# A change to a kernel

A Trainium2 kernel in raw Bass. Each change is traced through the code before it is run; then its result is given, and at the end why.

## The inputs

From the reference program:

~~~python
kernel_name = 'mk_adaln_ffn_d2_seqx_r4_2b4a86'
~~~

The reference program's inputs, by name, type and shape:

~~~text
x: float32 [2, 1024, 256]
fside_16xSxS_0: float32 [16, 1024, 1024]
cond_64: float32 [2, 64]
mask_BxS_bk0: bool [2, 1024]
L0_cond_g_in: float32 [256]
L0_cond_null_attn_bias: float32 [16]
L0_cond_Wq: float32 [256, 1024]
L0_cond_Wkv: float32 [256, 128]
L0_cond_Wo: float32 [1024, 256]
L0_cond_g_out: float32 [256]
L0_ffn_norm_weight: float32 [256]
L0_ffn_router_weight: float32 [16, 256]
L0_ffn_router_bias: float32 [16]
L0_ffn_fc1_weight: float32 [16, 1024, 256]
L0_ffn_fc1_bias: float32 [16, 1024]
L0_ffn_fc2_weight: float32 [16, 256, 1024]
L0_ffn_fc2_bias: float32 [16, 256]
L1_cond_wt: float32 [8, 256]
L1_cond_wg: float32 [8, 64]
L1_cond_w_gate: float32 [8, 256, 128]
L1_cond_w_up: float32 [8, 256, 128]
L1_cond_w_down: float32 [8, 128, 256]
L1_cond_sw_gate: float32 [256, 256]
L1_cond_sw_up: float32 [256, 256]
L1_cond_sw_down: float32 [256, 256]
L1_ffn_w_router: float32 [256, 8]
L1_ffn_w1: float32 [8, 256, 1024]
L1_ffn_b1: float32 [8, 1024]
L1_ffn_w2: float32 [8, 1024, 256]
L1_ffn_b2: float32 [8, 256]
~~~

## The kernel

This version passes the check below. Parts that the changes do not touch are left out, as marked.

~~~python
from contextlib import ExitStack
import concourse.bass as bass
from concourse import mybir
P = 128
F32 = mybir.dt.float32
I32 = mybir.dt.int32
U32 = mybir.dt.uint32
U8 = mybir.dt.uint8
F32R = mybir.dt.float32r
HIGH = -4096
ALU = mybir.AluOpType
ACT = mybir.ActivationFunctionType
AX = mybir.AxisListType.X
ds = bass.ds
B, N, D = 2, 1024, 256
KD = D // P
T = B * N // P
QT = N // P
H, DH = 16, 64
E0, F0 = 16, 1024
FC = F0 // P
# ... lines 22 to 31 left out
HT = T // HALVES
# ... lines 33 to 38 left out
EPS = 1e-5
# ... lines 40 to 44 left out
def bcast(ap, n):
    return ap.unsqueeze(2).to_broadcast([ap.shape[0], ap.shape[1], n])
def repeat(ap, n):
    return ap.unsqueeze(1).to_broadcast([ap.shape[0], n, ap.shape[1]])
def done(n):
    return n + 1
def moe_kernel(nc, x, bias, cond, condT, mask, g_in, null_bias, wq, wkv, wo, g_out, norm_w, rw, rb,
               w1, b1, w2, b2, wt, wg, wgate, wup, wdown, wdownT, wr, v1, c1, v2, c2, out, upto="end"):
    with ExitStack() as ctx:
        def sem(name):
            return ctx.enter_context(nc.semaphore(name))
        def sb(name, shape, dt=F32, into=ctx):
            return into.enter_context(nc.sbuf_tensor(name, shape, dt))
# ... lines 58 to 61 left out
        def ps(name, shape, into):
            return into.enter_context(nc.psum_tensor(name, shape, F32))
# ... lines 64 to 66 left out
        acc0 = dram("acc0", (B * N, D + 1))
# ... lines 68 to 72 left out
        ones = sb("ones", [P, P])
# ... lines 74 to 81 left out
        w_in = [sem(f"w_in{u}") for u in range(RING)]
        consts_done = sem("consts_done")
        x_in = sem("x_in")
# ... lines 85 to 87 left out
        def load_expert_at(eng, w1t, w2t, e, u):
            eng.dma_start(w1_sb[:, u], w1t[ds(e, 1)].rearrange("a (k p) f -> p (a k) f", p=P)).then_inc(w_in[u], 16)
            eng.dma_start(w2_sb[:, u], w2t[ds(e, 1)].rearrange("a (c p) d -> p (a c) d", p=P)).then_inc(w_in[u], 16)
# ... lines 91 to 104 left out
        lg_all = sb("lg", [P, T + 1, E0], into=mid)
        LT_all = sb("LT", [E0, B * N + P], into=mid)
        lg, LT = lg_all[:, 0:T], LT_all[:, 0:B * N]
        wq_in, wo_in = sem("wq_in"), sem("wo_in")
        att = ctx.enter_context(ExitStack())
        xnT = sb("xnT", [P, KD, B * N], into=att)
        kT = sb("kT", [P, B * N], into=att)
        v_sb = sb("v_sb", [P, T, DH], into=att)
        hide = sb("hide", [P, B * N], into=att)
        window = sb("window", [P, 2 * N - P], into=att)
        wq_sb = sb("wq_sb", [P, KD, H * DH], into=att)
        wo_sb = sb("wo_sb", [P, FC, D], into=att)
        wk2 = sb("wk2", [P, KD, 2, DH], into=att)
# ... lines 118 to 125 stand in the diff
        blockseq = sb("blockseq", [1, B, QT], into=att)
        anylive = sb("anylive", [1, B, QT], into=att)
        startf = sb("startf", [1, B], into=att)
        start = sb("start", [1, B], I32, into=att)
        zrow = sb("zrow", [P, D + 1], into=att)
        go_b = sb("go_b", [P, D], into=att)
        nw_b = sb("nw_b", [P, D], into=att)
        rw_sb = sb("rw_sb", [P, KD, E0], into=att)
# ... lines 134 to 140 stand in the diff
                sp.dma_start(mask8[:], mask.partition_broadcast(P)).then_inc(mask_in, 16)
                sp.dma_start(x_sb[:], x.rearrange("b (t p) d -> p (b t) d", p=P)).then_inc(x_in, 16)
# ... lines 143 to 149 stand in the diff
                sp.dma_start(rw_sb[:], rw).then_inc(att_in, 16)
                sp.dma_start(rb_b[:], rb.partition_broadcast(P)).then_inc(att_in, 16)
                sp.dma_start(go_b[:], g_out.partition_broadcast(P)).then_inc(att_in, 16)
# ... lines 153 to 165 stand in the diff
                pool.wait_ge(pool_step, 1)
                pool.affine_select(out=ident[:], in_=ident[:], compare_op=ALU.not_equal, fill=1.0, base=0,
                                   pattern=[[-1, P]], channel_multiplier=1).then_inc(consts_done, 1)
                pool.memset(ones[:], 1.0).then_inc(consts_done, 1)
                pool.memset(window[:], 0.0).then_inc(pool_step, 1)
                pool.wait_ge(pool_step, 2)
                pool.affine_select(out=window[:], in_=window[:], compare_op=ALU.is_ge, fill=HIDE, base=N - P,
                                   pattern=[[-1, 2 * N - P]], channel_multiplier=1).then_inc(pool_step, 1)
            @block.vector
            def _(dve):
                dve.wait_ge(mask_in, 16)
                dve.tensor_reduce(anylive[:], mask8[0:1, :].rearrange("p (b t k) -> p b t k", b=B, k=P),
                                  AX, ALU.max).then_inc(mask_step, 1)
# ... lines 179 to 182 left out
                dve.tensor_reduce(startf[:], anylive[:], AX, ALU.min).then_inc(mask_step, 1)
                dve.wait_ge(mask_step, 3)
                dve.tensor_scalar(start[:], startf[:], float(QT), None, ALU.add).then_inc(mask_step, 1)
                dve.tensor_scalar(hide[:], mask8[:], 1.0, -HIDE, ALU.subtract, ALU.mult).then_inc(mask_step, 1)
                dve.wait_ge(mask_step, 5)
        def live_tiles(eng, name, on_tile, on_keys=None, after=None):
            nq, nk = eng.alloc_register(name + "_nq"), eng.alloc_register(name + "_nk")
            eng.reg_mov(nq, 0)
            eng.reg_mov(nk, 0)
            with eng.Fori(0, B) as b:
                first = eng.value_load(start[0:1, ds(b, 1)], min_val=0, max_val=QT)
                with eng.If(first < QT):
                    with eng.Fori(first, QT) as qt:
                        if on_tile:
                            on_tile(b, qt, eng.snap(nq))
                        if on_keys:
                            with eng.Fori(first, qt + 1) as kt:
                                on_keys(b, qt, kt, eng.snap(nq), eng.snap(nk))
                                eng.reg_add(nk, nk, 1)
                        if after:
                            after(b, qt, eng.snap(nq), eng.snap(nk))
                        eng.reg_add(nq, nq, 1)
            return nq
        with ExitStack() as ph:
            xrow = sb("xrow", [P, D], into=ph)
# ... lines 208 to 215 stand in the diff
            sc = sb("sc", [P, H, P], into=ph)
            PT = sb("PT", [P, 2, 4, P], into=ph)
            O = sb("O", [P, H, DH], into=ph)
            OT = sb("OT", [P, FC, P], into=ph)
            qT = sb("qT", [P, FC, P], into=ph)
            kblk = sb("kblk", [P, P], into=ph)
            vblk = sb("vblk", [P, DH], into=ph)
            comb = sb("comb", [P, P], into=ph)
            st = sb("st", [P, 8, H], into=ph)
            MAX, LEN, TMAX, NEG, DIF, ALPHA, RS, RL = range(8)
            yr = sb("yr", [P, D], into=ph)
# ... lines 227 to 233 stand in the diff
            pO = ps("pO", [P, 2, 512], ph)
# ... lines 235 to 249 stand in the diff
                return tile.rearrange("p (a i r) k -> p a r i k", a=2, r=2)[:, g // 2, g % 2]
            def heads(g):
                return [8 * (g // 2) + g % 2 + 2 * i for i in range(4)]
            def keys_values_sp(sp):
# ... lines 254 to 259 stand in the diff
                    pool.tensor_copy(xnT[:, :, ds(b * N + qt * P, P)], xcol[:]).then_inc(xn_kept, 1)
                return live_tiles(pool, "pool_kv", tile)
            def keys_values_dve(dve):
                steps = [0]
                def link(ins):
                    steps[0] += 1
# ... lines 266 to 268 left out
                def tile_stats(b, qt, n):
                    t = b * QT + qt
                    dve.bn_stats(stats[:, ds(t, 1)].rearrange("p a s -> p (a s)"),
                                 x_sb[:, ds(t, 1)].rearrange("p a d -> p (a d)")).then_inc(stats_done, 1)
                tiles = live_tiles(dve, "dve_stats", tile_stats)
                dve.wait_ge(stats_done, done(dve.snap(tiles)))
                finish_moments(dve, link)
                link(dve.tensor_scalar(mom[:, TMP], mom[:, VAR], EPS, None, ALU.add))
                dve.wait_ge(rooted, 1)
                link(dve.reciprocal(mom[:, RSTD], mom[:, TMQ]))
                def tile(b, qt, n):
                    t = b * QT + qt
                    dve.wait_ge(xn_t, done(n))
                    dve.tensor_scalar(xrow[:], x_sb[:, ds(t, 1)].rearrange("p a d -> p (a d)"),
# ... lines 283 to 288 stand in the diff
                dve.wait_ge(unseen_kept, 1)
            def keys_values_act(act):
                act.wait_ge(att_in, 16 * ATT_LOADS)
                act.activation(nv2[:], repeat(nv[:], 2), ACT.Copy).then_inc(nv2_ready, 1)
                act.wait_ge(nv2_turned, 1)
# ... lines 294 to 302 stand in the diff
                    for k in range(KD):
                        act.activation(xcol[:, k], pt[:, k * P:(k + 1) * P], ACT.Copy, scale=gcol[:, k:k + 1]).then_inc(xn_col, 1)
                    act.wait_ge(kv_done, n + 1)
                    act.activation(kT[:, ds(b * N + qt * P, P)], pk[:, 0:P], ACT.Copy).then_inc(kv_kept, 1)
                    act.activation(v_sb[:, ds(b * QT + qt, 1)].rearrange("p a d -> p (a d)"), pv[:, 0:DH],
                                   ACT.Copy).then_inc(kv_kept, 1)
                live_tiles(act, "act_kv", tile)
            def keys_values_pe(pe):
                pe.wait_ge(consts_done, 3)
                pe.wait_ge(att_in, 16 * ATT_LOADS)
                pe.wait_ge(nv2_ready, 1)
                pe.transpose(pn[:, 0:P], nv2[:].rearrange("p a d -> p (a d)"), ident[:]).then_inc(nv2_turned, 1)
                pe.wait_ge(nv2_kept, 1)
# ... lines 316 to 318 left out
                ins.then_inc(unseen_done, 1)
                def tile(b, qt, n):
                    pe.wait_ge(xn_row, n + 1)
                    for k in range(KD):
                        ins = pe.transpose(pt[:, k * P:(k + 1) * P], xrow[:, k * P:(k + 1) * P], ident[:])
# ... lines 324 to 327 left out
                    pe.wait_ge(kv_kept, done(2 * n))
                    for k in range(KD):
                        pe.matmul(pk[:, 0:P], wk2[:, k].rearrange("p a d -> p (a d)"), xcol[:, k],
                                  start=(k == 0), stop=(k == KD - 1))
                    for k in range(KD):
                        ins = pe.matmul(pv[:, 0:DH], xcol[:, k], wv[:, k], start=(k == 0), stop=(k == KD - 1))
                    ins.then_inc(kv_done, 1)
                return live_tiles(pe, "pe_kv", tile)
# ... lines 336 to 346 stand in the diff
                        sp.wait_ge(bias_in, done(nk * 16))
                        sp.wait_ge(sc_ready, done(nk * 4))
                        sp.dma_start(bias_sb[:, ds(nk % 2, 1)].rearrange("p a h k -> p (a h) k"),
                                     bias[:, ds(qt * P, P), ds(kt * P, P)].rearrange("h q k -> q h k")).then_inc(bias_in, 16)
                    live_tiles(sp, "sp_att", None, keys)
                    sp.wait_ge(acc0_zero, 16)
                    for u in range(RING):
                        load_expert(sp, w1, w2, u, u)
                @block.gpsimd
                def _(pool):
# ... lines 357 to 362 stand in the diff
                        pool.tensor_tensor(comb[:], window[:, ds((kt - qt + QT - 1) * P, P)],
                                           hide[:, ds(b * N + kt * P, P)], ALU.add).then_inc(comb_ready, 1)
                        pool.tensor_copy(kblk[:], kT[:, ds(b * N + kt * P, P)]).then_inc(staged, 1)
                        pool.tensor_copy(vblk[:], v_sb[:, ds(b * QT + kt, 1)].rearrange("p a d -> p (a d)")).then_inc(staged, 1)
                        pool.wait_ge(comb_ready, nk + 1)
                        pool.wait_ge(bias_in, done(nk * 16 + 16))
# ... lines 369 to 375 stand in the diff
                        pe.wait_ge(f_step, n * FSTEP + FSTEP)
                        for k in range(KD):
                            ins = pe.transpose(pS[:, 0, k * P:(k + 1) * P], row[:, k * P:(k + 1) * P], ident[:])
                        ins.then_inc(row_turned, 1)
                    def route(n):
                        pe.wait_ge(col_ready, n + 1)
                        for k in range(KD):
                            ins = pe.matmul(pS[:, 1, 0:E0], col[:, k], rw_sb[:, k], start=(k == 0), stop=(k == KD - 1))
                        ins.then_inc(lg_done, 1)
                    def turn_logits(n):
# ... lines 386 to 393 stand in the diff
                                ins.then_inc(ot_done, 1)
                    def project(n):
                        pe.wait_ge(ot_ready, n + 1)
                        pe.wait_ge(ot_high, n + 1)
                        for c in range(FC):
                            ins = pe.matmul(pO[:, 0, 0:D], OT[:, c], wo_sb[:, c], start=(c == 0), stop=(c == FC - 1))
                        ins.then_inc(o_proj, 1)
                    def busy(bank, n):
                        for _ in range(n):
# ... lines 403 to 409 stand in the diff
                        for c in range(FC):
# ... lines 411 to 428 stand in the diff
                                ins.then_inc(s_done, 1)
                        busy(pT[:, 1, 0:P], 28)
                        def turn(g):
                            pe.wait_ge(p_ready, nk * 16 + 4 * g + 4)
                            if g >= 2:
                                pe.wait_ge(pt_ready, nk * 4 + g - 1)
                            for i, h in enumerate(heads(g)):
                                ins = pe.transpose(pT[:, g % 2, i * P:(i + 1) * P], sc[:, h], ident[:])
                            ins.then_inc(t_done, 1)
                        def weigh(g):
# ... lines 439 to 442 left out
                            ins.then_inc(pv_done, 1)
                        turn(0)
                        busy(pT[:, 1, 0:P], 6)
                        for g in range(1, 4):
                            turn(g)
                            weigh(g - 1)
                        weigh(3)
                    def after(b, qt, nq, nk):
                        pe.wait_ge(sc_ready, done(nk * 4 + 4))
                        turn_row(nq)
                        busy(pS[:, 3, 0:P], 14)
# ... lines 454 to 461 stand in the diff
                    turn_logits(tiles)
                @block.scalar
                def _(act):
# ... lines 465 to 473 stand in the diff
                    def rows_out(n, to, rows):
                        act.wait_ge(f_step, n * FSTEP + FSTEP)
                        act.dma_start(to, rows).then_inc(row_out, 16)
                    def dead_rows_out(n):
                        with act.If(n < 1):
# ... lines 479 to 498 stand in the diff
                            act.wait_ge(k_step, done(nk * KSTEP + NEGATED[g]))
                            for h in heads(g):
                                act.activation(sc[:, h], sc[:, h], ACT.Exp, bias=st[:, NEG, h:h + 1],
                                               accum_out=st[:, RS, h:h + 1]).then_inc(p_ready, 1)
                        for g in range(3):
                            exps(g)
                        act.wait_ge(k_step, done(nk * KSTEP + NEGATED[3]))
                        act.activation(st[:, ALPHA], st[:, DIF], ACT.Exp).then_inc(alpha_ready, 1)
                        exps(3)
                    def after(b, qt, nq, nk):
                        columns(nq)
                        act.wait_ge(ot_done, nq * 2 + 4)
                        act.activation(OT[:, FC // 2:FC].rearrange("p c q -> p (c q)"), pT[:, 1], ACT.Copy).then_inc(ot_high, 1)
                        dead_logits(nq)
# ... lines 513 to 541 stand in the diff
                        dve.wait_ge(ot_done, 2 * n + 1)
# ... lines 543 to 568 stand in the diff
                        dve.wait_ge(lg_done, n + 1)
                        dve.tensor_tensor(lgr[:], pS[:, 1, 0:E0], rb_b[:], ALU.add).then_inc(lg_row, 1)
# ... lines 571 to 576 stand in the diff
                        dve.tensor_scalar(LT_all[:, ds(tile * P, P)], pS[0:E0, 2, 0:P], 1.0, None,
                                          ALU.mult).then_inc(q_done, 1)
                    dve.tensor_copy(pO[:, 0, 0:D], unseen[:]).then_inc(o_proj, 1)
                    def queries(b, qt, nq):
                        dve.wait_ge(ot_done, nq * 2 + 2)
# ... lines 582 to 589 stand in the diff
                        dve.wait_ge(k_done, done(nk * 2))
                        dve.wait_ge(k_step, done(at))
                        mine = [[by_bank(st[:, n], g) for n in range(8)] for g in range(4)]
                        def put(step, ins):
                            ins.then_inc(k_step, 1)
                        def add(g):
                            dve.wait_ge(bias_ready, done(nk * 4 + g + 1))
                            dve.wait_ge(s_done, nk * 4 + g + 1)
                            dve.tensor_tensor(by_bank(sc[:], g), pS[:, g].rearrange("p (i k) -> p i k", k=P),
                                              by_bank(bias_sb[:, ds(nk % 2, 1)].rearrange("p a h k -> p (a h) k"), g),
                                              ALU.add).then_inc(sc_ready, 1)
                        def largest(g, step):
                            dve.wait_ge(sc_ready, done(nk * 4 + g + 5))
                            put(step, dve.tensor_reduce(mine[g][TMAX], by_bank(sc[:], g), AX, ALU.max))
                        def joined(g, step, wait):
                            dve.wait_ge(k_step, done(at + wait))
                            put(step, dve.tensor_tensor(mine[g][TMAX], mine[g][TMAX], mine[g][MAX], ALU.max))
                        def shifts(g, step, wait):
                            dve.wait_ge(k_step, done(at + wait))
# ... lines 609 to 626 left out
                        dve.wait_ge(k_step, done(at + 16))
                        put(17, dve.tensor_copy(st[:, MAX], st[:, TMAX]))
                        def keep(g):
                            dve.wait_ge(t_done, nk * 4 + g + 1)
                            if g >= 2:
                                dve.wait_ge(pv_done, done(nk * 4 + g - 1))
# ... lines 633 to 636 left out
                        put(18, dve.tensor_tensor(O[:], O[:], bcast(st[:, ALPHA], DH), ALU.mult))
                        put(19, dve.tensor_tensor(st[:, LEN], st[:, LEN], st[:, ALPHA], ALU.mult))
                        keep(2)
                        keep(3)
                        dve.wait_ge(k_step, done(at + 19))
                        put(20, dve.tensor_tensor(st[:, LEN], st[:, LEN], st[:, RS], ALU.add))
                        for half in range(2):
                            dve.wait_ge(pv_done, done(nk * 4 + 2 * half + 2))
                            mine = O[:, 8 * half:8 * half + 8].rearrange("p h d -> p (h d)")
                            dve.tensor_tensor(mine, mine, pO[:, half], ALU.add).then_inc(k_done, 1)
                    def after(b, qt, nq, nk):
                        dve.wait_ge(k_done, done(nk * 2))
# ... lines 649 to 666 stand in the diff
        with ExitStack() as picked:
            b1_sb = sb("b1_sb", [P, E0, FC], into=picked)
            b2_sb = sb("b2_sb", [P, E0, D], into=picked)
            with ExitStack() as ph:
                top = sb("top", [P, 2, T], into=ph)
                chunk = sb("chunk", [P, CAP // 8, CW], into=ph)
# ... lines 673 to 694 left out
                soft, soft_exp, gates_out, step, e_in, chunk_in, lists_in, pe_step, c_step = [
                    sem(n) for n in ("soft", "soft_exp", "gates_out", "pick_step", "e_in", "chunk_in", "lists_in",
# ... lines 697 to 699 left out
                with nc.Block() as block:
                    @block.sync
                    def _(sp):
                        sp.dma_start(chunk[:, 0], LT[:].rearrange("e (c k) -> e c k", c=CPE)).then_inc(chunk_in, 16)
                        sp.dma_start(b1_sb[:], b1).then_inc(e_in, 16)
                        sp.dma_start(b2_sb[:].rearrange("p e d -> p (e d)"), b2.partition_broadcast(P)).then_inc(e_in, 16)
                        sp.wait_ge(soft, 5)
                        sp.dma_start(table[0:B * N, D:ROW].rearrange("(t p) e -> p t e", p=P), lg[:]).then_inc(gates_out, 16)
# ... lines 708 to 733 left out
                    def _(dve):
                        dve.tensor_reduce(top[:, 0], lg[:], AX, ALU.max).then_inc(soft, 1)
                        dve.wait_ge(soft, 1)
                        dve.tensor_tensor(lg[:], lg[:], bcast(top[:, 0], E0), ALU.subtract).then_inc(soft, 1)
                        dve.wait_ge(soft_exp, 1)
                        dve.tensor_reduce(top[:, 0], lg[:], AX, ALU.add).then_inc(soft, 1)
                        dve.wait_ge(soft, 3)
                        dve.reciprocal(top[:, 1], top[:, 0]).then_inc(soft, 1)
                        dve.wait_ge(soft, 4)
                        dve.tensor_tensor(lg[:], lg[:], bcast(top[:, 1], E0), ALU.mult).then_inc(soft, 1)
# ... lines 744 to 823 left out
                    def _(act):
                        act.wait_ge(soft, 2)
                        act.activation(lg[:], lg[:], ACT.Exp).then_inc(soft_exp, 1)
# ... lines 827 to 857 left out
            def expert_phase(tag, src, width, dst, out_width, gidx, sidx, gates, from_row, b1t, b2t, w1t, w2t,
                             experts, act_fn, counts):
                with ExitStack() as ph:
# ... lines 861 to 870 left out
                    (gathered, turned, xt_ready, fc1_done, gelu_done, fc2_done, y_read, yg_ready, scattered, gi_set,
                     si_set, spare_set) = [sem(f"{tag}_{n}") for n in names]
# ... lines 873 to 893 left out
                    with nc.Block() as block:
                        @block.sync
                        def _(sp):
                            for s in (fc2_done, y_read, yg_ready):
                                sp.sem_inc(s, 1)
                            with sp.Fori(0, experts // RING - 1) as r:
                                for u in range(RING):
                                    if counts is None:
                                        sp.wait_ge(fc2_done, done(RING * r + u + 1))
                                    else:
                                        end = sp.value_load(counts[1][0:1, ds(RING * r + u, 1)], min_val=0, max_val=BLK)
                                        sp.wait_ge(fc2_done, done(end))
                                    load_expert_at(sp, w1t, w2t, RING * r + u + RING, u)
                        @block.gpsimd
                        def _(pool):
                            def gather(j, n):
                                pool.tensor_copy(gi[:], gidx[:, ds(j, 1)] if not isinstance(j, int) else gidx[:, j:j + 1]).then_inc(gi_set, 1)
# ... lines 911 to 914 left out
                            pool.dma_start(held[:, 1:2], ones[:, 0:1]).then_inc(scattered, 16)
# ... lines 916 to 920 left out
                            def body(j, e, u):
# ... lines 922 to 928 left out
                                pool.tensor_copy(si[:], sidx[:, ds(j, 1)]).then_inc(si_set, 1)
                                pool.wait_ge(yg_ready, done(j + 1))
# ... lines 931 to 936 left out
                        def _(pe):
# ... lines 938 to 947 left out
                            def body(j, e, u):
# ... lines 949 to 956 left out
                                pe.wait_ge(y_read, done(j))
# ... lines 958 to 963 left out
                        def _(act):
                            def body(j, e, u):
                                act.wait_ge(fc2_done, done(j))
                                for c in range(FC):
                                    if c % 4 == 0:
                                        act.wait_ge(fc1_done, j * 2 + c // 4 + 1)
                                    act.activation(hT[:, c], pH[:, c // 4, (c % 4) * P:(c % 4 + 1) * P], act_fn,
                                                   bias=b1t[:, ds(e, 1), c]).then_inc(gelu_done, 1)
# ... lines 972 to 1010 left out
        before = sb("before", [P, P], into=late)
# ... lines 1012 to 1028 left out
        at = sb("at", [P, 2, HT], into=late)
# ... lines 1030 to 1056 left out
        M_SET, LESS, PROBS, BLOCKS, READ = range(1, 6)
# ... lines 1058 to 1064 left out
        class Slots:
# ... lines 1066 to 1073 left out
            def dve_first(self, dve, link):
                rows = router_rows(self.hf)
# ... lines 1076 to 1080 left out
            def dve_second(self, dve, link):
                rows = router_rows(self.hf)
# ... lines 1083 to 1105 left out
            def rows_out(self, eng):
                eng.wait_ge(r_dve, 5 * self.hf + PROBS)
                rows = slice(self.hf * HT * P, (self.hf + 1) * HT * P)
# ... lines 1109 to 1113 left out
            def dve_blocks(self, dve, link):
                mine = blocks[:, self.hf]
# ... lines 1116 to 1191 left out
        with ExitStack() as dense:
            NCH, CH = 4, 512
            TC = CH // P
# ... lines 1195 to 1208 left out
            lg = sb("lg2", [P, T, E1], into=dense)
# ... lines 1210 to 1221 left out
            half = TC * (D + 1)
# ... lines 1223 to 1257 left out
            with nc.Block() as block:
# ... lines 1259 to 1362 left out
                def _(pe):
# ... lines 1364 to 1412 left out
                    def busy(n):
                        for _ in range(n):
                            pe.transpose(pG[:, 0:P], ident[:], ident[:])
# ... lines 1416 to 1467 left out
                def _(act):
# ... lines 1469 to 1493 left out
                    for s in range(LAST + 1):
# ... lines 1495 to 1518 left out
                        if s == 1:
                            for c in range(NCH):
# ... lines 1521 to 1523 left out
                                act.activation(lT[:, c % 2], pl[0:2 * E1, c % 2], ACT.Identity,
                                               bias=cond_bias[:, c * CH // N:c * CH // N + 1]).then_inc(lt_ready, 1)
# ... lines 1526 to 1648 left out
        with ExitStack() as ph:
# ... lines 1650 to 1684 left out
            with nc.Block() as block:
# ... lines 1686 to 1786 left out
                def _(act):
# ... lines 1788 to 1800 left out
                    def body(j, q, first):
# ... lines 1802 to 1805 left out
                        for c in range(FC):
                            act.wait_ge(fc1_done, j * FC + c + 1)
                            act.activation(h[:, c], pH[:, c % HBANKS, 0:WIDE], ACT.Gelu_apprx_tanh,
                                           bias=c1_sb[:, e, c:c + 1]).then_inc(gelu_done, 1)
# ... lines 1810 to 1901 left out
~~~

## The check

Each version is built for the chip and then run in the instruction-level simulator with its race detector on. The run must end, and the outputs must be finite and agree with the reference within bounds. A version can fail by a data race, a semaphore race, a deadlock, NaN or inf, wrong values, a read of memory that it has not written, or a refusal by the build. The simulator fills memory that was never written with NaN and refuses most reads of bytes that still belong to an earlier tile.

## Change 1, to the kernel above

~~~diff
--- before.py
+++ after.py
@@ -118,8 +118,8 @@
         wv = sb("wv", [P, KD, DH], into=att)
         gcol = sb("gcol", [P, KD], into=att)
         mask8 = sb("mask8", [P, B * N], U8, into=att)
-        nkT = sb("nkT", [P, B], into=att)
-        nk2 = sb("nk2", [P, 2], into=att)
+        nkb = sb("nkb", [P, DH], into=att)
+        wn = sb("wn", [P, KD, H], into=att)
         nv = sb("nv", [P, DH], into=att)
         unseen = sb("unseen", [P, D], into=att)
         nullb = sb("nullb", [P, H], into=att)
@@ -134,7 +134,7 @@
         rb_b = sb("rb_b", [P, E0], into=att)
         att_in, mask_in, moments, rooted, zeroed, acc0_zero, mask_step, pool_step = [
             sem(n) for n in ("att_in", "mask_in", "moments", "rooted", "zeroed", "acc0_zero", "mask_step", "pool_step")]
-        ATT_LOADS = 12
+        ATT_LOADS = 11
         with nc.Block() as block:
             @block.sync
             def _(sp):
@@ -143,7 +143,7 @@
                 sp.dma_start(gcol[:], g_in).then_inc(att_in, 16)
                 for half in range(2):
                     sp.dma_start(wk2[:, :, half], wkv[:, 0:DH].rearrange("(k p) n -> p k n", p=P)).then_inc(att_in, 16)
-                    sp.dma_start(nkT[half * DH:(half + 1) * DH, :], condT).then_inc(att_in, 16)
+                sp.dma_start(nkb[:], cond[0:1, :].partition_broadcast(P)).then_inc(att_in, 16)
                 sp.dma_start(wv[:], wkv[:, DH:2 * DH].rearrange("(k p) n -> p k n", p=P)).then_inc(att_in, 16)
                 sp.dma_start(nv[:], cond[1:2, :].partition_broadcast(P)).then_inc(att_in, 16)
                 sp.dma_start(nullb[:], null_bias.partition_broadcast(P)).then_inc(att_in, 16)
@@ -153,13 +153,10 @@
                 sp.dma_start(nw_b[:], norm_w.partition_broadcast(P)).then_inc(att_in, 16)
                 sp.dma_start(wo_sb[:], wo.rearrange("(c p) d -> p c d", p=P)).then_inc(wo_in, 16)
                 sp.dma_start(wq_sb[:], wq.rearrange("(k p) n -> p k n", p=P)).then_inc(wq_in, 16)
-                sp.wait_ge(zeroed, 1)
-                sp.dma_start(acc0.rearrange("(t p) d -> p t d", p=P), repeat(zrow[:], T)).then_inc(acc0_zero, 16)
             @block.gpsimd
             def _(pool):
                 pool.iota(blockseq[:], pattern=[[0, B], [1, QT]], base=-QT, channel_multiplier=0,
                           allow_small_or_imprecise_dtypes=True).then_inc(consts_done, 1)
-                pool.memset(nk2[:], 0.0)
                 pool.memset(stats[:], 0.0)
                 pool.memset(zrow[:], 0.0).then_inc(zeroed, 1)
                 pool.memset(ident[:], 0.0).then_inc(pool_step, 1)
@@ -208,8 +205,8 @@
             xcol = sb("xcol", [P, KD, P], into=ph)
             nv2 = sb("nv2", [P, 2, DH], into=ph)
             nv2T = sb("nv2T", [P, P], into=ph)
-            nv2_ready, nv2_turned, nv2_kept, unseen_done, unseen_kept, nk2_done = [
-                sem(n) for n in ("nv2_ready", "nv2_turned", "nv2_kept", "unseen_done", "unseen_kept", "nk2_done")]
+            nv2_ready, nv2_turned, nv2_kept, unseen_done, unseen_kept, wn_parts, wn_done = [
+                sem(n) for n in ("nv2_ready", "nv2_turned", "nv2_kept", "unseen_done", "unseen_kept", "wn_parts", "wn_done")]
             stats_done, xn_row, xn_t, xn_col, xn_kept, kv_done, kv_kept = [
                 sem(n) for n in ("stats_done", "xn_row", "xn_t", "xn_col", "xn_kept", "kv_done", "kv_kept")]
             bias_sb = sb("bias_sb", [P, 2, H, P], into=ph)
@@ -227,7 +224,7 @@
             row = sb("row", [P, D], into=ph)
             col = sb("col", [P, KD, P], into=ph)
             st6 = sb("st6", [P, 6], into=ph)
-            mv = sb("mv", [P, 8], into=ph)
+            mv = sb("mv", [P, 9], into=ph)
             lgr = sb("lgr", [P, E0], into=ph)
             pS = ps("pS", [P, 4, 512], ph)
             pT = ps("pT", [P, 2, 512], ph)
@@ -235,15 +232,16 @@
             pt, pk, pv, pn = [pS[:, n] for n in range(4)]
             (q_proj, q_ready, null_done, q_step, bias_in, staged, comb_ready, bias_ready, s_done, sc_ready, k_step, p_ready,
              alpha_ready, t_done, pt_ready, pv_done, k_done, o_ready, ot_done, ot_ready, o_proj, q_done, f_step, f_root,
-             row_turned, col_ready, lg_done, lg_row, lt_done, lt_kept, row_out, ot_high, dead_kept, dead_rows) = [sem("t_" + n) for n in (
+             row_turned, col_ready, lg_done, lg_row, lt_done, lt_kept, row_out, ot_high, dead_kept, dead_rows, q_staged) = [sem("t_" + n) for n in (
                  "q_proj", "q_ready", "null_done", "q_step", "bias_in", "staged", "comb_ready", "bias_ready", "s_done",
                  "sc_ready", "k_step", "p_ready", "alpha_ready", "t_done", "pt_ready", "pv_done", "k_done", "o_ready",
                  "ot_done", "ot_ready", "o_proj", "q_done", "f_step", "f_root", "row_turned", "col_ready", "lg_done",
-                 "lg_row", "lt_done", "lt_kept", "row_out", "ot_high", "dead_kept", "dead_rows")]
+                 "lg_row", "lt_done", "lt_kept", "row_out", "ot_high", "dead_kept", "dead_rows", "q_staged")]
             QSTEP = 4
             KSTEP = 20
             NEGATED = (5, 9, 13, 16)
-            FSTEP = 24
+            FSTEP = 9
+            ROOTED = 7
             def by_bank(tile, g):
                 if len(tile.shape) == 2:
                     return tile.rearrange("p (a i r) -> p a r i", a=2, r=2)[:, g // 2, g % 2]
@@ -254,6 +252,10 @@
                 for s in (stats_done, xn_t, xn_kept, kv_kept):
                     sp.sem_inc(s, 1)
             def keys_values_pool(pool):
+                pool.wait_ge(wq_in, 16)
+                pool.wait_ge(att_in, 16 * ATT_LOADS)
+                pool.tensor_tensor(sc[:].rearrange("p h (k d) -> p k h d", k=KD), wq_sb[:].rearrange("p k (h d) -> p k h d", d=DH),
+                                   nkb[:].unsqueeze(1).unsqueeze(1).to_broadcast([P, KD, H, DH]), ALU.mult).then_inc(wn_parts, 1)
                 def tile(b, qt, n):
                     pool.wait_ge(xn_col, 2 * n + 2)
                     pool.tensor_tensor(held[:, 0:1], ones[:, 0:1], ones[:, 0:1], ALU.mult)
@@ -283,6 +285,8 @@
                                       mom[:, MEAN, ds(t, 1)], mom[:, RSTD, ds(t, 1)],
                                       ALU.subtract, ALU.mult).then_inc(xn_row, 1)
                 live_tiles(dve, "dve_kv", tile)
+                dve.wait_ge(wn_parts, 1)
+                dve.tensor_reduce(wn[:], sc[:].rearrange("p h (k d) -> p k h d", k=KD), AX, ALU.add).then_inc(wn_done, 1)
                 dve.wait_ge(unseen_done, 1)
                 dve.wait_ge(att_in, 16 * ATT_LOADS)
                 dve.tensor_copy(unseen[:], pn[:, 0:D]).then_inc(unseen_kept, 1)
@@ -294,9 +298,6 @@
                 act.activation(nv2T[:], pn[:, 0:P], ACT.Copy).then_inc(nv2_kept, 1)
                 act.wait_ge(moments, 8)
                 act.activation(mom[:, TMQ], mom[:, TMP], ACT.Sqrt).then_inc(rooted, 1)
-                for half in range(2):
-                    rows = slice(half * DH, (half + 1) * DH)
-                    act.activation(nk2[rows, half:half + 1], nkT[rows, 0:1], ACT.Copy).then_inc(nk2_done, 1)
                 def tile(b, qt, n):
                     act.wait_ge(xn_t, done(n + 1))
                     act.wait_ge(xn_kept, done(n))
@@ -336,11 +337,12 @@
             with nc.Block() as block:
                 @block.sync
                 def _(sp):
-                    for s in (bias_in, pv_done, bias_ready, row_out, k_step, k_done, q_done):
+                    for s in (bias_in, pv_done, bias_ready, row_out, k_step, k_done, q_done, dead_rows, dead_kept, null_done):
                         sp.sem_inc(s, 1)
                     keys_values_sp(sp)
                     sp.sem_inc(ot_done, 2)
-                    for s in (o_ready, ot_ready, ot_high):
+                    sp.sem_inc(o_ready, 2)
+                    for s in (ot_ready, ot_high):
                         sp.sem_inc(s, 1)
                     sp.sem_inc(sc_ready, 5)
                     def keys(b, qt, kt, nq, nk):
@@ -357,6 +359,9 @@
                     tiles = pool.snap(keys_values_pool(pool))
                     pool.wait_ge(kv_kept, done(tiles * 2))
                     held_here(pool, 1)
+                    def queries(b, qt, nq):
+                        pool.wait_ge(null_done, done(nq))
+                        pool.tensor_copy(xcol[:], xnT[:, :, ds(b * N + qt * P, P)]).then_inc(q_staged, 1)
                     def keys(b, qt, kt, nq, nk):
                         pool.wait_ge(pv_done, done(nk * 4))
                         pool.wait_ge(bias_ready, done(nk * 4))
@@ -369,7 +374,7 @@
                         for g in range(4):
                             part = by_bank(bias_sb[:, ds(nk % 2, 1)].rearrange("p a h k -> p (a h) k"), g)
                             pool.tensor_tensor(part, part, repeat(comb[:], 4), ALU.add).then_inc(bias_ready, 1)
-                    live_tiles(pool, "pool_att", None, keys)
+                    live_tiles(pool, "pool_att", queries, keys)
                 @block.tensor
                 def _(pe):
                     def turn_row(n):
@@ -386,8 +391,9 @@
                         pe.wait_ge(lg_row, n + 1)
                         pe.transpose(pS[0:E0, 2, 0:P], lgr[:], ident[:]).then_inc(lt_done, 1)
                     def turn_heads(n):
-                        pe.wait_ge(o_ready, n + 1)
                         for c in range(FC):
+                            if c % 4 == 0:
+                                pe.wait_ge(o_ready, 2 * n + c // 4 + 1)
                             ins = pe.transpose(pT[:, c // 4, (c % 4) * P:(c % 4 + 1) * P],
                                                O[:, 2 * c:2 * c + 2].rearrange("p h d -> p (h d)"), ident[:])
                             if c % 4 == 3:
@@ -403,7 +409,7 @@
                             pe.transpose(bank, ident[:], ident[:])
                     projected = pe.snap(keys_values_pe(pe))
                     pe.wait_ge(unseen_kept, 1)
-                    pe.wait_ge(nk2_done, 2)
+                    pe.wait_ge(wn_done, 1)
                     pe.wait_ge(wq_in, 16)
                     def queries(b, qt, nq):
                         pe.wait_ge(xn_kept, done(projected))
@@ -411,18 +417,20 @@
                             for k in range(KD):
                                 ins = pe.matmul(pT[:, c // 4, (c % 4) * P:(c % 4 + 1) * P], wq_sb[:, k, c * P:(c + 1) * P],
                                                 xnT[:, k, ds(b * N + qt * P, P)], start=(k == 0), stop=(k == KD - 1))
-                        ins.then_inc(q_proj, 1)
-                        busy(pS[:, 3, 0:P], 28)
-                        pe.wait_ge(q_ready, nq * 2 + 2)
-                        pe.wait_ge(f_step, nq * FSTEP + 1)
-                        for c in range(FC):
-                            ins = pe.matmul(pO[:, 0, 2 * c:2 * c + 2], qT[:, c], nk2[:], start=True, stop=True)
+                            if c % 4 == 3:
+                                ins.then_inc(q_proj, 1)
+                        pe.wait_ge(q_staged, nq + 1)
+                        for k in range(KD):
+                            ins = pe.matmul(pO[:, 1, 0:H], xcol[:, k], wn[:, k], start=(k == 0), stop=(k == KD - 1))
                         ins.then_inc(null_done, 1)
+                        busy(pS[:, 3, 0:P], 4)
                     def keys(b, qt, kt, nq, nk):
                         pe.wait_ge(q_done, done(nq))
                         pe.wait_ge(staged, nk * 2 + 2)
                         for h in range(H):
                             at = (h % 2) * DH
+                            if h % 8 == 0:
+                                pe.wait_ge(q_ready, nq * 2 + h // 8 + 1)
                             ins = pe.matmul(pS[:, 2 * (h // 8) + h % 2, (h % 8 // 2) * P:(h % 8 // 2 + 1) * P],
                                             qT[at:at + DH, h // 2], kblk[at:at + DH, :], start=True, stop=True)
                             if h % 8 >= 6:
@@ -454,8 +462,8 @@
                         turn_heads(nq + 1)
                         route(nq)
                         busy(pS[:, 3, 0:P], 4)
+                        turn_logits(nq)
                         project(nq + 1)
-                        turn_logits(nq)
                     tiles = pe.snap(live_tiles(pe, "pe_att", queries, keys, after))
                     turn_row(tiles)
                     route(tiles)
@@ -465,9 +473,9 @@
                     keys_values_act(act)
                     last = act.alloc_register("act_last")
                     act.reg_mov(last, T)
-                    def root(n, at):
-                        act.wait_ge(f_step, n * FSTEP + at)
-                        act.activation(mv[:, 6:7], mv[:, 5:6], ACT.Sqrt).then_inc(f_root, 1)
+                    def root(n):
+                        act.wait_ge(f_step, n * FSTEP + ROOTED)
+                        act.activation(mv[:, 6:7], mv[:, 5:6], ACT.Sqrt, bias=mv[:, 2:3]).then_inc(f_root, 1)
                     def columns(n):
                         act.wait_ge(row_turned, n + 1)
                         act.activation(col[:].rearrange("p k t -> p (k t)"), pS[:, 0, 0:D], ACT.Copy).then_inc(col_ready, 1)
@@ -479,20 +487,22 @@
                             act.wait_ge(f_step, FSTEP)
                             act.dma_start(table[0:B * N, 0:D].rearrange("(t p) d -> p t d", p=P),
                                           repeat(row[:], T)).then_inc(dead_rows, 16)
+                            act.wait_ge(zeroed, 1)
+                            act.dma_start(acc0.rearrange("(t p) d -> p t d", p=P), repeat(zrow[:], T)).then_inc(acc0_zero, 16)
                     def dead_logits(n):
                         with act.If(n < 1):
                             act.wait_ge(lt_kept, 1)
-                            act.activation(lg[:], repeat(lg_all[:, T], T), ACT.Copy).then_inc(dead_kept, 1)
+                            act.activation(lg[:], repeat(lg_all[:, T], T), ACT.Copy)
                             act.wait_ge(q_done, done(1))
                             act.activation(LT[:].rearrange("e (t p) -> e t p", p=P), repeat(LT_all[:, B * N:], T),
-                                           ACT.Copy).then_inc(dead_kept, 1)
+                                           ACT.Copy).then_inc(dead_kept, T)
                     def queries(b, qt, nq):
-                        root(nq, 9)
-                        act.wait_ge(q_proj, nq + 1)
+                        act.activation(mv[:, 8:9], ones[:, 0:1], ACT.Sqrt)
                         for g in range(2):
+                            act.wait_ge(q_proj, nq * 2 + g + 1)
                             act.activation(qT[:, 4 * g:4 * g + 4].rearrange("p c q -> p (c q)"), pT[:, g], ACT.Copy,
                                            scale=DH ** -0.5).then_inc(q_ready, 1)
-                        root(nq, 22)
+                        root(nq)
                         dead_rows_out(nq)
                     def keys(b, qt, kt, nq, nk):
                         def exps(g):
@@ -513,29 +523,17 @@
                         rows_out(nq, table[ds(act.snap(last) * P, P), 0:D], row[:])
                         act.reg_mov(last, b * QT + qt)
                     tiles = act.snap(live_tiles(act, "act_att", queries, keys, after))
-                    root(tiles, 9)
-                    root(tiles, 22)
+                    root(tiles)
                     columns(tiles)
                     dead_rows_out(tiles)
                     dead_logits(tiles)
                     rows_out(tiles, table[ds(act.snap(last) * P, P), 0:D], row[:])
-                    act.wait_ge(dead_rows, 16)
+                    act.wait_ge(dead_rows, done(16))
                     act.wait_ge(row_out, done(16 * (tiles + 1)))
                     act.activation(held[:, 0:1], ones[:, 0:1], ACT.Copy)
                 @block.vector
                 def _(dve):
                     keys_values_dve(dve)
-                    def moments_of(at, rows):
-                        dve.bn_stats(st6[:], rows).then_inc(f_step, 1)
-                        dve.wait_ge(f_step, at + 1)
-                        dve.tensor_tensor(mv[:, 1:2], st6[:, 1:2], st6[:, 4:5], ALU.add).then_inc(f_step, 1)
-                        dve.tensor_tensor(mv[:, 2:3], st6[:, 1:2], st6[:, 4:5], ALU.subtract).then_inc(f_step, 1)
-                        dve.tensor_tensor(mv[:, 4:5], st6[:, 2:3], st6[:, 5:6], ALU.add).then_inc(f_step, 1)
-                        dve.wait_ge(f_step, at + 4)
-                        dve.tensor_scalar(mv[:, 0:1], mv[:, 1:2], 0.5, None, ALU.mult).then_inc(f_step, 1)
-                        dve.tensor_tensor(mv[:, 3:4], mv[:, 2:3], mv[:, 2:3], ALU.mult).then_inc(f_step, 1)
-                        dve.tensor_scalar(mv[:, 5:6], mv[:, 4:5], 1.0 / D, EPS, ALU.mult, ALU.add).then_inc(f_step, 1)
-                        dve.wait_ge(f_step, at + 7)
                     last = dve.alloc_register("dve_last")
                     dve.reg_mov(last, T)
                     def turned(n):
@@ -543,27 +541,25 @@
                         dve.tensor_copy(OT[:, 0:FC // 2].rearrange("p c q -> p (c q)"), pT[:, 0]).then_inc(ot_ready, 1)
                     def norms(n, heads_done):
                         at = n * FSTEP
+                        y = pO[:, 0, 0:D]
                         dve.wait_ge(o_proj, heads_done)
-                        dve.tensor_copy(yr[:], pO[:, 0, 0:D]).then_inc(f_step, 1)
+                        dve.bn_stats(st6[:], y).then_inc(f_step, 1)
                         dve.wait_ge(f_step, at + 1)
-                        moments_of(at + 1, yr[:])
-                        dve.scalar_tensor_tensor(mv[:, 5:6], mv[:, 3:4], 0.25, mv[:, 5:6], ALU.mult, ALU.add).then_inc(f_step, 1)
-                        dve.wait_ge(f_root, n * 2 + 1)
+                        dve.bn_aggr(mv[:, 0:2], st6[:]).then_inc(f_step, 1)
+                        dve.wait_ge(f_step, at + 2)
+                        dve.scalar_tensor_tensor(yr[:], y, mv[:, 0:1], go_b[:], ALU.subtract, ALU.mult).then_inc(f_step, 1)
+                        dve.tensor_scalar(mv[:, 2:3], mv[:, 1:2], EPS, EPS * EPS, ALU.mult, ALU.add).then_inc(f_step, 1)
+                        dve.wait_ge(f_step, at + 3)
+                        dve.bn_stats(st6[:], yr[:]).then_inc(f_step, 1)
+                        dve.wait_ge(f_step, at + 5)
+                        dve.bn_aggr(mv[:, 3:5], st6[:]).then_inc(f_step, 1)
+                        dve.wait_ge(f_step, at + 6)
+                        dve.scalar_tensor_tensor(mv[:, 5:6], mv[:, 3:4], mv[:, 3:4], mv[:, 4:5], ALU.mult, ALU.add).then_inc(f_step, 1)
+                        dve.wait_ge(f_root, n + 1)
                         dve.reciprocal(mv[:, 7:8], mv[:, 6:7]).then_inc(f_step, 1)
-                        dve.wait_ge(f_step, at + 10)
-                        dve.tensor_scalar(yr[:], yr[:], mv[:, 0:1], mv[:, 7:8], ALU.subtract, ALU.mult).then_inc(f_step, 1)
-                        dve.wait_ge(f_step, at + 11)
-                        dve.tensor_tensor(yr[:], yr[:], go_b[:], ALU.mult).then_inc(f_step, 1)
-                        dve.wait_ge(f_step, at + 12)
-                        moments_of(at + 12, yr[:])
-                        dve.tensor_tensor(mv[:, 4:5], mv[:, 0:1], mv[:, 0:1], ALU.mult).then_inc(f_step, 1)
-                        dve.scalar_tensor_tensor(mv[:, 5:6], mv[:, 3:4], 0.25, mv[:, 5:6], ALU.mult, ALU.add).then_inc(f_step, 1)
-                        dve.wait_ge(f_step, at + 21)
-                        dve.tensor_tensor(mv[:, 5:6], mv[:, 5:6], mv[:, 4:5], ALU.add).then_inc(f_step, 1)
-                        dve.wait_ge(f_root, n * 2 + 2)
-                        dve.reciprocal(mv[:, 7:8], mv[:, 6:7]).then_inc(f_step, 1)
-                        dve.wait_ge(f_step, at + 23)
+                        dve.wait_ge(f_step, at + 8)
                         dve.wait_ge(row_out, done(n * 16))
+                        dve.wait_ge(dead_rows, done(n))
                         dve.scalar_tensor_tensor(row[:], yr[:], mv[:, 7:8], nw_b[:], ALU.mult, ALU.mult).then_inc(f_step, 1)
                     def router(n):
                         dve.wait_ge(lg_done, n + 1)
@@ -571,6 +567,7 @@
                     def keep(n):
                         tile = dve.snap(last)
                         dve.wait_ge(lg_row, n + 1)
+                        dve.wait_ge(dead_kept, done(n))
                         dve.tensor_scalar(lg_all[:, ds(tile, 1)].rearrange("p a e -> p (a e)"), lgr[:], 1.0, None,
                                           ALU.mult).then_inc(lt_kept, 1)
                         dve.wait_ge(lt_done, n + 1)
@@ -582,8 +579,8 @@
                         dve.memset(st[:, LEN], 1.0).then_inc(q_step, 1)
                         dve.tensor_copy(O[:], repeat(nv[:], H)).then_inc(q_step, 1)
                         norms(nq, nq + 1)
-                        dve.wait_ge(null_done, nq + 1)
-                        dve.tensor_tensor(st[:, MAX], pO[:, 0, 0:H], nullb[:], ALU.add).then_inc(q_step, 1)
+                        dve.wait_ge(null_done, done(nq + 1))
+                        dve.scalar_tensor_tensor(st[:, MAX], pO[:, 1, 0:H], DH ** -0.5, nullb[:], ALU.mult, ALU.add).then_inc(q_step, 1)
                     def keys(b, qt, kt, nq, nk):
                         at = nk * KSTEP
                         dve.wait_ge(q_step, nq * QSTEP + 3)
@@ -649,18 +646,18 @@
                         dve.wait_ge(k_step, done(nk * KSTEP))
                         dve.reciprocal(st[:, RL], st[:, LEN]).then_inc(q_step, 1)
                         dve.wait_ge(q_step, nq * QSTEP + 4)
-                        dve.tensor_tensor(O[:], O[:], bcast(st[:, RL], DH), ALU.mult).then_inc(o_ready, 1)
+                        for half in range(2):
+                            mine = O[:, 8 * half:8 * half + 8]
+                            dve.tensor_tensor(mine, mine, bcast(st[:, RL, 8 * half:8 * half + 8], DH), ALU.mult).then_inc(o_ready, 1)
                         turned(nq + 1)
                         router(nq)
                         keep(nq)
-                        dve.wait_ge(dead_kept, 2)
-                        dve.wait_ge(dead_rows, 16)
                         dve.reg_mov(last, b * QT + qt)
                     tiles = dve.snap(live_tiles(dve, "dve_att", queries, keys, after))
                     norms(tiles, tiles + 1)
                     router(tiles)
                     keep(tiles)
-                    dve.wait_ge(dead_kept, 2)
+                    dve.wait_ge(dead_kept, done(T))
         if upto == "att":
             return
         att.close()
~~~

### Trace

1. The hunks, in order.
   - Declarations: `nkT`, `nk2` go; `nkb` [P,64] and `wn` [P,KD,H] come.
   - `ATT_LOADS` 12 to 11; the two `nkT` loads become one `nkb` load. The `acc0` DMA leaves SP; the `nk2` memset goes.
   - `nk2_done` becomes `wn_parts`, `wn_done`; `mv` gains a column; `q_staged` is added; `FSTEP` 24 to 9, `ROOTED = 7`.
   - Pool multiplies `wq_sb` by `nkb` into `sc`; VectorE reduces it to `wn`; the ACT `nk2` copies go.
   - SP adds base increments to `dead_rows`, `dead_kept`, `null_done`; `o_ready` base becomes 2.
   - Pool gains `queries`, which fills `xcol`. `turn_heads` waits by halves. The null matmul goes to `pO[:, 1]`; `q_proj` counts halves; keys wait `q_ready` by halves; `turn_logits` precedes `project`.
   - ACT: one `root` with a bias, a dummy Sqrt into `mv[:, 8:9]`, the `acc0` DMA, `dead_kept` by T.
   - VectorE: `norms` is rewritten to read `pO[:, 0]`; the dead waits move; `O` is scaled in halves.

2. Loads: gcol, wk2 twice, nkb, wv, nv, nullb, rw, rb, go_b, nw_b make 11, which matches `ATT_LOADS = 11`. Growth is a few hundred bytes per partition.

3. Is `wn` the same null logit? `sc` viewed `p k h d` has KD*DH = 128 = P. The product over d summed gives wn[c,h] = Σ wq[c,h·64+d]·nk[d]. The matmul of `xcol[:, k]` with `wn[:, k]` gives [tokens, H]. The scale `DH ** -0.5`, formerly inside `qT`, is now in the `scalar_tensor_tensor`. `cond[0:1, :]` replaces `nkT[rows, 0:1]`, beside `cond[1:2, :]` for nv. Pool waits `wq_in` and `att_in`; VectorE waits `wn_parts`; PE waits `wn_done`. The scores overwrite `sc` later on VectorE, after that reduce. All operands of the Pool product and of the VectorE reduce are in SBUF.

4. Is the algebra of `norms` right? With z = (y−m)·g and r² = 1/(var+eps), z·r/sqrt(ms·r²+eps) equals z/sqrt(ms+eps·(var+eps)). `mv[:, 2:3]` is EPS·var+EPS², `mv[:, 5:6]` is mean²+var of z, and Sqrt adds the bias. That agrees.

5. `f_step` for n=0: bn_stats 1, bn_aggr 2, yr 3, mv2 4, bn_stats 5, bn_aggr 6, mv5 7, reciprocal 8, row 9. Waits are 1, 2, 3, 5, 6, then ACT at 7, then 8. The wait at 3 covers `yr`, and VectorE's queue is strict FIFO, as the Trainium skill's TensorE page states. At 7 `mv[:, 2:3]` is complete too. For n=1 the first wait is 10, which also covers the row write at 9 before `mv`, `yr` are rewritten. `f_root` is n+1, one per tile. Each VectorE instruction has one PSUM input at most.

6. The null matmul used to wait on `q_ready` and `f_step`; what replaces those waits?
   - It now writes bank 1 of `pO` while `norms` reads bank 0, so the skill's PSUM collision rule is respected.
   - Bank 1's earlier reader is the last `pO[:, half]` add. `turn_heads` waits `o_ready`, whose increments follow `dve.wait_ge(k_done, done(nk * 2))`.
   - Bank 0 is next written by `weigh`. It follows `turn(0)` on PE, which waits `p_ready`; ACT's exps wait `k_step`, and VectorE issues those steps after `norms` has waited at+8. `y` has been read by then.
   - `pT` is next written by `busy(pT[:, 1, 0:P], 28)`, after scores that wait `q_ready` for both halves.

7. Half counts. `q_proj` gives 2 per tile, waited at `nq * 2 + g + 1`. Heads 0..7 use qT 0..3, the first half. `o_ready` starts at 2; tile 0 calls `turn_heads(1)` and waits 3 and 4, met by the two halves; tile 15 waits 33 and 34, with 2+32 reached. c=4 starts at O head 8, the second half.

8. `null_done` starts at 1. Pool at nq=0 waits 1, at nq=1 waits 2, after the first matmul has read `xcol`. VectorE waits `done(nq + 1)` = 2 at nq=0. Before the first `xcol` write, `kv_kept` at `done(tiles * 2)` implies that the projection matmuls have ended.
   Is Pool's own `xnT` write complete before its read? For nq≥1, `null_done` follows PE's `xn_kept` wait for every tile. For nq=0 with two or more tiles, ACT's `xn_kept` wait for tile 1 precedes the last `kv_kept`. With exactly one live tile only `held_here(pool, 1)` stands between; its body is left out.

9. `dead_kept`: base 1, plus T=16 on the second ACT copy. keep(0) waits 1 and writes slot T. keep(1) waits 2, so both copies are done, since ACT is FIFO too. keep(16) waits 17, and so does the end. With no live tiles, keep(0) comes first, then the copies.

10. `dead_rows`: base 1, plus 16 by DMA. norms(0) waits 1; norms(1) waits `done(1)` = 2; norms(16) waits 17.
   The question is whether 2 proves the DMA done. The Trainium skill's DMA page says that only the full 16 means all data landed, so on silicon value 2 could pass while `row` is still being read or table rows still written. Where the simulator posts the +16 as one step, 2 can only be met by a completed DMA. The printed lines do not settle which. Between the DMA's issue and norms(1) lies a whole tile of attention, so even stepwise increments have time to land, though a strict detector could object.

11. `acc0`: `dead_rows_out` fires once, at nq=0 or at `tiles` = 0, after `zeroed`. SP waits `acc0_zero` 16 after its key loop, so the `acc0` DMA has read `zrow` before the block ends.

12. The order `turn_logits(nq)`, `project(nq+1)`: `lg_row` needs `lg_done`, from `route`; `ot_high` comes from ACT before `dead_logits`, and `ot_ready` from `turned`, before `router`. ACT's `dead_logits` waits `lt_kept` and `q_done`, which `keep` gives, `q_done` after `turn_logits`. No cycle appears. `mv[:, 8:9]` is touched by ACT alone.

13. Forecast: counts, banks and algebra close. The riskiest access is the rewrite of `row` in norms(1) behind `dve.wait_ge(dead_rows, done(n))`, which holds if a DMA's increment arrives whole. Second is the +16 on a compute instruction, where the skill says compute semaphores step by 1; third is the `xnT` read with one live tile. None is certain to fail, so a pass is expected.

Verdict before the run: it passes the check (chance of passing: 73 in 100).

### Result

The version failed with a data race.

~~~text
RaceCondition: Single-core race (core 0)
WRITE(xcol) without proper synchronization with prior op READ(xcol) which is Pool instruction #20, but this WRITE is only synchronized with Pool instructions through #18.
Prior Instruction I-258 :  PL TensorCopy out=[dt.float32@xnT_set:R[Pool_tmp_267][[4096, 128], [2048, 2], [1, 128]]] in=[dt.float32@xcol_set:[[256, 128], [1, 256]]]  update:S[xn_kept]++1
Current Instruction I-316 :  PL TensorCopy out=[dt.float32@xcol_set:[[256, 128], [1, 256]]] in=[dt.float32@xnT_set:R[Pool_tmp_325][[4096, 128], [2048, 2], [1, 128]]]  update:S[t_q_staged]++1
~~~

## Trying a fix

Pool's I-316, the new `queries` copy into `xcol`, overwrites what Pool's own I-258 (#20) still reads; ordering is proven only through #18. For the last tile, index `tiles - 1`, ACT waits `done(n)` on `xn_kept`, covering every `xnT` copy but the last. `kv_kept` at `done(tiles * 2)` inherits just that, and first-tile `null_done` is the base increment. Step 8 weighed the PE readers and `xnT`, not this read. The added `tensor_copy(xcol...)` set it off. Pool must wait `xn_kept` at `done(tiles)`; once before the loop suffices and also covers reading `xnT`. A like slip: norms(1) rewrites `row` at `dead_rows` 2, while the Trainium skill's DMA page demands the full 16; `after` must wait 17.

~~~diff
--- before.py
+++ after.py
@@ -359,4 +359,5 @@
                     tiles = pool.snap(keys_values_pool(pool))
                     pool.wait_ge(kv_kept, done(tiles * 2))
+                    pool.wait_ge(xn_kept, done(tiles))
                     held_here(pool, 1)
                     def queries(b, qt, nq):
@@ -560,5 +561,4 @@
                         dve.wait_ge(f_step, at + 8)
                         dve.wait_ge(row_out, done(n * 16))
-                        dve.wait_ge(dead_rows, done(n))
                         dve.scalar_tensor_tensor(row[:], yr[:], mv[:, 7:8], nw_b[:], ALU.mult, ALU.mult).then_inc(f_step, 1)
                     def router(n):
@@ -653,4 +653,5 @@
                         router(nq)
                         keep(nq)
+                        dve.wait_ge(dead_rows, done(16))
                         dve.reg_mov(last, b * QT + qt)
                     tiles = dve.snap(live_tiles(dve, "dve_att", queries, keys, after))
~~~

`xn_kept` has one base increment and one per Pool copy, so `done(tiles)` is reached exactly when the last copy has ended, and it needs no later event. The `dead_rows` wait of 17 is met by the base and one DMA, issued in ACT's `queries` at tile 0 after step 9, so no cycle arises; with no live tile it is never reached. A second fault in the rewritten `norms` or the left-out lines is the remaining risk. A pass is likely. Chance of passing: 83 in 100.

The patched version passed the check.

The pass confirms that the `xn_kept` wait closes the reported pair; the patched version was not run on a chip. That wait cures it and gives up only overlap between the last copy and what follows on Pool. No run tested the `dead_rows` move alone. "`after` must wait 17" is too strong: `norms` could wait 17 from tile 1 on. As placed, it takes back one line of the change.

## Why change 1 failed

The rule is the checker's, shown by the message: program order on Pool does not order a write after an earlier read. Before the change ACT was the only writer of `xcol` shown, and its own per-tile `xn_kept` wait kept it behind Pool's reads.

Only the checker objects to this pair, as far as the Trainium skill's GPSIMD page goes: its hazard needs a different core on the partitions. Both operands start at partition 0, so each core overwrites only what it has itself read.

The trace in hindsight. Step 8 is where the trace went wrong. It closed `xcol` with "`kv_kept` at `done(tiles * 2)` implies that the projection matmuls have ended". That is true of PE's reads, but it assumed that PE was the only reader. The kernel listing prints Pool's own reader, `pool.tensor_copy(xnT[:, :, ds(b * N + qt * P, P)], xcol[:]).then_inc(xn_kept, 1)`.

Step 10 leaned on "a whole tile of attention" giving a DMA time to land. Elapsed time orders nothing. Whether the check would have refused the wait for 2 is not shown: the first run stopped at `xcol`, and the patched version waits for 17.

To carry over. When a buffer gets a new writer, list every reader, the writing engine's own last read included, and check that some wait, direct or through another engine, or an explicit drain stands between that read and the write and passes only after that read has completed. A wait through another engine's per-tile semaphore may stop one trip short.
